# Moving the odd units of the weight-dequantization pipeline from the ScalarE conversion path to VectorE, with new semaphores

A Trainium2 kernel in raw Bass, reviewed for correctness before it was run.

## The reference

~~~python
import numpy as np
import jax
import jax.numpy as jnp
def _softmax(x, axis=-1):
    return jax.nn.softmax(x, axis=axis)
def _gelu(x):
    return jax.nn.gelu(x, approximate=True)
def _silu(x):
    return jax.nn.silu(x)
def _sigmoid(x):
    return jax.nn.sigmoid(x)
def _layernorm(x, axis=-1, eps=1e-05):
    m = jnp.mean(x, axis=axis, keepdims=True)
    v = jnp.var(x, axis=axis, keepdims=True)
    return (x - m) / jnp.sqrt(v + eps)
def _scatter_add(tgt, idx, src, axis=0):
    return tgt.at[idx].add(src)
def _segment_sum(src, seg, n):
    return jax.ops.segment_sum(src, seg, n)
kernel_name = 'mk_xattn_ffn_d1_seqx_r8_d8fa98'
def setup_inputs(seed: int=0):
    np.random.seed(seed)
    _w = jnp.asarray
    def _rec_inputs():
        import jax
        import jax.numpy as jnp
        _rk = jax.random.key(seed)
        x = 7.22e-05 + 1 * jax.random.normal(jax.random.fold_in(_rk, 1), (32, 64, 512), jnp.float32)
        _lenS = 64 - jax.random.randint(jax.random.fold_in(_rk, 7), (32,), 0, max(1, 64 // 4) + 1, jnp.int32)
        _lenS2 = 64 - jax.random.randint(jax.random.fold_in(_rk, 8), (32,), 0, max(1, 64 // 4) + 1, jnp.int32)
        _ctx_4096P = jax.random.normal(jax.random.fold_in(_rk, 11), (32, 16, 512), jnp.float32)
        _ctx_4096c = jax.random.dirichlet(jax.random.fold_in(_rk, 511), 0.3 * jnp.ones((16,), jnp.float32), (32, 64))
        _ctx_4096t = jnp.einsum('bsk,bkd->bsd', _ctx_4096c, _ctx_4096P)
        _ctx_4096t = _ctx_4096t * jax.lax.rsqrt(jnp.mean(jnp.square(_ctx_4096t)) + 1e-12) * 0.953939
        ctx_4096 = 4.13588e-05 + 0.999923 * (_ctx_4096t + 0.3 * jax.random.normal(jax.random.fold_in(_rk, 611), (32, 64, 512), jnp.float32))
        return (x, ctx_4096)
    x, ctx_4096 = _rec_inputs()
    def _L0_xattn_setup():
        import jax, jax.numpy as jnp
        import numpy as np
        import math
        D_MODEL = 128
        NHEAD = 16
        MAX_SUP = 4
        DK = D_MODEL // NHEAD
        DM = D_MODEL * MAX_SUP
        B, S = (2, 128)
        key = jax.random.key(seed)
        ks = jax.random.split(key, 12)
        std = 0.02
        inp = {'q': jax.random.normal(ks[0], (B, S, DM), jnp.float32), 'k': jax.random.normal(ks[1], (B, S, DM), jnp.float32), 'v': jax.random.normal(ks[2], (B, S, DM), jnp.float32), 'Wq': jax.random.normal(ks[3], (DM, DM), jnp.float32) * std, 'bq': jnp.zeros((DM,), jnp.float32), 'Wk': jax.random.normal(ks[4], (DM, DM), jnp.float32) * std, 'bk': jnp.zeros((DM,), jnp.float32), 'Wv': jax.random.normal(ks[5], (DM, DM), jnp.float32) * std, 'bv': jnp.zeros((DM,), jnp.float32), 'interference': jax.random.normal(ks[6], (NHEAD, MAX_SUP, MAX_SUP), jnp.float32), 'amp': jnp.ones((1,), jnp.float32), 'Wo': jax.random.normal(ks[7], (DM, DM), jnp.float32) * std, 'bo': jnp.zeros((DM,), jnp.float32)}
        return inp
    _L0_xattn_all = _L0_xattn_setup()
    _L0_xattn_in = {k: v for k, v in _L0_xattn_all.items() if k in ('Wq', 'bq', 'Wk', 'bk', 'Wv', 'bv', 'interference', 'amp', 'Wo', 'bo')}
    del _L0_xattn_all
    def _L0_ffn_setup():
        import jax, jax.numpy as jnp
        import numpy as np
        HIDDEN = 512
        INTER = 1376
        GROUP = 128
        B, S = (4, 256)
        NIB = jnp.uint32(15)
        def _pack_rows(nib):
            r = nib.reshape(-1, 8, nib.shape[-1])
            shifts = (jnp.arange(8, dtype=jnp.uint32) * 4)[None, :, None]
            return jnp.sum(r << shifts, axis=1, dtype=jnp.uint32)
        def _pack_cols(nib):
            r = nib.reshape(nib.shape[0], -1, 8)
            shifts = (jnp.arange(8, dtype=jnp.uint32) * 4)[None, None, :]
            return jnp.sum(r << shifts, axis=2, dtype=jnp.uint32)
        def _dequant(qw, qz, sc, g_idx):
            shifts = jnp.arange(8, dtype=jnp.uint32) * 4
            wq = qw[:, None, :] >> shifts[None, :, None] & NIB
            wq = wq.reshape(-1, qw.shape[1]).astype(jnp.float32)
            zq = qz[:, :, None] >> shifts[None, None, :] & NIB
            zq = zq.reshape(qz.shape[0], -1).astype(jnp.float32) + 1.0
            return sc[g_idx] * (wq - zq[g_idx])
        key = jax.random.key(seed)
        ks = jax.random.split(key, 7)
        n_groups = HIDDEN // GROUP
        n_groups_d = INTER // GROUP
        x = jax.random.normal(ks[0], (B, S, HIDDEN), jnp.float32)
        nib_w_gu = jax.random.randint(ks[1], (HIDDEN, 2 * INTER), 0, 16).astype(jnp.uint32)
        nib_z_gu = jax.random.randint(ks[2], (n_groups, 2 * INTER), 0, 15).astype(jnp.uint32)
        qweight_gu = _pack_rows(nib_w_gu)
        qzeros_gu = _pack_cols(nib_z_gu)
        scales_gu = jax.random.uniform(ks[3], (n_groups, 2 * INTER), jnp.float32, 0.005, 0.02)
        g_idx_gu = jnp.arange(HIDDEN, dtype=jnp.int32) // GROUP
        nib_w_d = jax.random.randint(ks[4], (INTER, HIDDEN), 0, 16).astype(jnp.uint32)
        nib_z_d = jax.random.randint(ks[5], (n_groups_d, HIDDEN), 0, 15).astype(jnp.uint32)
        qweight_down = _pack_rows(nib_w_d)
        qzeros_down = _pack_cols(nib_z_d)
        scales_down = jax.random.uniform(ks[6], (n_groups_d, HIDDEN), jnp.float32, 0.005, 0.02)
        g_idx_down = jnp.arange(INTER, dtype=jnp.int32) // GROUP
        return {'x': x, 'qweight_gu': qweight_gu, 'qzeros_gu': qzeros_gu, 'scales_gu': scales_gu, 'g_idx_gu': g_idx_gu, 'qweight_down': qweight_down, 'qzeros_down': qzeros_down, 'scales_down': scales_down, 'g_idx_down': g_idx_down}
    _L0_ffn_all = _L0_ffn_setup()
    _L0_ffn_in = {k: v for k, v in _L0_ffn_all.items() if k in ('qweight_gu', 'qzeros_gu', 'scales_gu', 'g_idx_gu', 'qweight_down', 'qzeros_down', 'scales_down', 'g_idx_down')}
    del _L0_ffn_all
    return {'x': x, 'ctx_4096': ctx_4096, 'L0_xattn_Wq': _L0_xattn_in['Wq'], 'L0_xattn_bq': _L0_xattn_in['bq'], 'L0_xattn_Wk': _L0_xattn_in['Wk'], 'L0_xattn_bk': _L0_xattn_in['bk'], 'L0_xattn_Wv': _L0_xattn_in['Wv'], 'L0_xattn_bv': _L0_xattn_in['bv'], 'L0_xattn_interference': _L0_xattn_in['interference'], 'L0_xattn_amp': _L0_xattn_in['amp'], 'L0_xattn_Wo': _L0_xattn_in['Wo'], 'L0_xattn_bo': _L0_xattn_in['bo'], 'L0_ffn_qweight_gu': _L0_ffn_in['qweight_gu'], 'L0_ffn_qzeros_gu': _L0_ffn_in['qzeros_gu'], 'L0_ffn_scales_gu': _L0_ffn_in['scales_gu'], 'L0_ffn_g_idx_gu': _L0_ffn_in['g_idx_gu'], 'L0_ffn_qweight_down': _L0_ffn_in['qweight_down'], 'L0_ffn_qzeros_down': _L0_ffn_in['qzeros_down'], 'L0_ffn_scales_down': _L0_ffn_in['scales_down'], 'L0_ffn_g_idx_down': _L0_ffn_in['g_idx_down']}
def reference(x, ctx_4096, L0_xattn_Wq, L0_xattn_bq, L0_xattn_Wk, L0_xattn_bk, L0_xattn_Wv, L0_xattn_bv, L0_xattn_interference, L0_xattn_amp, L0_xattn_Wo, L0_xattn_bo, L0_ffn_qweight_gu, L0_ffn_qzeros_gu, L0_ffn_scales_gu, L0_ffn_g_idx_gu, L0_ffn_qweight_down, L0_ffn_qzeros_down, L0_ffn_scales_down, L0_ffn_g_idx_down):
    import jax
    import jax.numpy as jnp
    def _L0_xattn_ref(q, k, v, Wq, bq, Wk, bk, Wv, bv, interference, amp, Wo, bo):
        import jax, jax.numpy as jnp
        import numpy as np
        import math
        D_MODEL = 128
        NHEAD = 16
        MAX_SUP = 4
        DK = D_MODEL // NHEAD
        DM = D_MODEL * MAX_SUP
        B, S = (2, 128)
        b, s, dm = q.shape
        H, M = (interference.shape[0], interference.shape[1])
        dk = dm // (H * M)
        def proj(x, W, bias):
            y = x @ W.T + bias
            y = y.reshape(b, s, H, dk, M)
            return jnp.transpose(y, (0, 2, 1, 3, 4))
        qh = proj(q, Wq, bq)
        kh = proj(k, Wk, bk)
        vh = proj(v, Wv, bv)
        def interfere(x):
            return x + 0.1 * amp[0] * jnp.einsum('bhsdi,hij->bhsdj', x, interference)
        qh, kh, vh = (interfere(qh), interfere(kh), interfere(vh))
        scores = jnp.einsum('bhqdm,bhkdm->bhqkm', qh, kh) / math.sqrt(dk)
        weights = jax.nn.softmax(scores, axis=3)
        out = jnp.einsum('bhqkm,bhkdm->bhqdm', weights, vh)
        out = jnp.transpose(out, (0, 2, 1, 3, 4)).reshape(b, s, dm)
        return out @ Wo.T + bo
    def _L0_ffn_ref(x, qweight_gu, qzeros_gu, scales_gu, g_idx_gu, qweight_down, qzeros_down, scales_down, g_idx_down):
        import jax, jax.numpy as jnp
        import numpy as np
        HIDDEN = 512
        INTER = 1376
        GROUP = 128
        B, S = (4, 256)
        NIB = jnp.uint32(15)
        def _pack_rows(nib):
            r = nib.reshape(-1, 8, nib.shape[-1])
            shifts = (jnp.arange(8, dtype=jnp.uint32) * 4)[None, :, None]
            return jnp.sum(r << shifts, axis=1, dtype=jnp.uint32)
        def _pack_cols(nib):
            r = nib.reshape(nib.shape[0], -1, 8)
            shifts = (jnp.arange(8, dtype=jnp.uint32) * 4)[None, None, :]
            return jnp.sum(r << shifts, axis=2, dtype=jnp.uint32)
        def _dequant(qw, qz, sc, g_idx):
            shifts = jnp.arange(8, dtype=jnp.uint32) * 4
            wq = qw[:, None, :] >> shifts[None, :, None] & NIB
            wq = wq.reshape(-1, qw.shape[1]).astype(jnp.float32)
            zq = qz[:, :, None] >> shifts[None, None, :] & NIB
            zq = zq.reshape(qz.shape[0], -1).astype(jnp.float32) + 1.0
            return sc[g_idx] * (wq - zq[g_idx])
        w_gu = _dequant(qweight_gu, qzeros_gu, scales_gu, g_idx_gu)
        inter = jnp.einsum('bsh,hf->bsf', x, w_gu)
        gate, up = (inter[..., :INTER], inter[..., INTER:])
        h = jax.nn.silu(gate) * up
        w_d = _dequant(qweight_down, qzeros_down, scales_down, g_idx_down)
        return jnp.einsum('bsf,fh->bsh', h, w_d)
    x = x + _L0_xattn_ref(_layernorm(x, axis=-1), ctx_4096, ctx_4096, L0_xattn_Wq, L0_xattn_bq, L0_xattn_Wk, L0_xattn_bk, L0_xattn_Wv, L0_xattn_bv, L0_xattn_interference, L0_xattn_amp, L0_xattn_Wo, L0_xattn_bo)
    x = x + _L0_ffn_ref(_layernorm(x, axis=-1), L0_ffn_qweight_gu, L0_ffn_qzeros_gu, L0_ffn_scales_gu, L0_ffn_g_idx_gu, L0_ffn_qweight_down, L0_ffn_qzeros_down, L0_ffn_scales_down, L0_ffn_g_idx_down)
    return x
_drawn_inputs = setup_inputs
def setup_inputs(seed=0):
    import zlib
    import numpy as np
    out = dict(_drawn_inputs(seed))
    spreads = {'L0_xattn_bq': (0.0, 0.8),
     'L0_xattn_bk': (0.0, 0.8),
     'L0_xattn_bv': (0.0, 0.1),
     'L0_xattn_bo': (0.0, 0.1)}
    factors = {'L0_xattn_Wq': 4.326, 'L0_xattn_Wk': 4.162}
    for name, (base, spread) in spreads.items():
        noise = np.random.default_rng([zlib.crc32(name.encode()), seed]).standard_normal(out[name].shape)
        drawn = base * np.exp(spread * noise) if base else spread * noise
        out[name] = jnp.asarray(drawn.astype(out[name].dtype))
    for name, factor in factors.items():
        out[name] = (out[name] * factor).astype(out[name].dtype)
    return out
~~~

## The kernel before

This version passed the check below.

Parts that the change does not touch are left out, as marked.

~~~python
import math
from contextlib import ExitStack
import concourse.bass as bass
from concourse import mybir
P = 128
F32 = mybir.dt.float32
F16 = mybir.dt.float16
BF16 = mybir.dt.bfloat16
I32 = mybir.dt.int32
U32 = mybir.dt.uint32
ALU = mybir.AluOpType
ACT = mybir.ActivationFunctionType
AX_X = mybir.AxisListType.X
ABSMAX = bass.bass_isa.ReduceOp.absmax
BATCH, SEQ, DM = 32, 64, 512
HEADS, SUP, DK = 16, 4, 8
INTER, GROUPS_GU, GROUPS_D = 1376, 4, 10
EPS = 1e-5
KB = DM // P
TOK = 256
TILES = TOK // P
NCHUNK = BATCH * SEQ // TOK
NB = TOK // SEQ
SLOTS = NB * HEADS // 4
FB = (INTER + P - 1) // P
UNITS = (FB + 1) // 2
VROW = 36
VCOLS = 2 * DK + 1
PAIR = 2 * KB * 2 * VCOLS
LN_SCALE = 64.0
P_SCALE = 4096.0
TOP = 14
PASSES = ((0, 0), (0, 1), (1, 0))
T_ORDER = ["x2T0", "x2T1", "cT0", "cT1", "xT0", "xT1", "oT0", "oT1"]
T_LAST = [n for n in T_ORDER if n[0] not in "cx" or n[:2] == "x2"]
T_USES = len(T_ORDER)
T_BEFORE = 2
EXTRAS = ((("cT0",), ("cT1",)), ((), ()), (("xT0",), ("xT1",)), (("oT0",), ()))
FFN_UNITS = 12 * 2 * FB + 2 * 2 * 3 * FB
PRE, EACH, TAIL = (24, 24), (24, 6, 18, 24), (12, 16, 14, 18)
BUDGET = list(PRE) + list(EACH) * NB + list(TAIL)
SLICES = len(BUDGET)
ENDS = [sum(BUDGET[:k + 1]) for k in range(SLICES)]
assert ENDS[-1] == FFN_UNITS
IN_BATCH = [[len(PRE) + len(EACH) * b + j for j in range(len(EACH))] for b in range(NB)]
AT_TAIL = [len(PRE) + len(EACH) * NB + j for j in range(len(TAIL))]
WORDER = (1, 2, 0, 3)
GU_COLS = [(h * INTER + c0, n) for h in range(2) for c0, n in ((0, 512), (512, 512), (1024, INTER - 1024))]
PIECES = [[(kb, False, c0, n) for c0, n in GU_COLS[3 * h:3 * h + 3]] for kb in range(KB) for h in range(2)]
PIECES += [[(fb, True, 0, DM) for fb in range(f0, min(f0 + 2, FB))] for f0 in range(0, FB, 2)]
DQ_UNITS = [(i, unit) for i, piece in enumerate(PIECES) for unit in piece]
ND = len(DQ_UNITS)
PARTS = 3
TICKS = ND + 5
PLACES = ["scales", "w0", "w1", "keys", "values"]
TICKS_AT = {"scales": 6, "w0": 6, "w1": 8, "keys": 10, "values": 10}
assert sum(TICKS_AT.values()) == TICKS
def ticks(place):
    before = sum(TICKS_AT[p] for p in PLACES[:PLACES.index(place)])
    return range(before, before + TICKS_AT[place])
def width(block):
    return min(P, INTER - P * block)
def reached(engine, semaphore, value):
    if isinstance(value, int) and value <= 0:
        return
    engine.wait_ge(semaphore, value)
def build(nc, x, ctx_in, Wq, bq, Wk, bk, Wv, bv, interference, amp, Wo, bo,
          qw_gu, qz_gu, sc_gu, gi_gu, qw_d, qz_d, sc_d, gi_d, out):
    with ExitStack() as stack:
        def sb(name, shape, dt):
            return stack.enter_context(nc.sbuf_tensor(name, shape, dt))
        def sem(name):
            return stack.enter_context(nc.semaphore(name))
        WT = sb("WT", [P, 4, 2, KB, DM], F16)
        WGU = sb("WGU", [P, 2, KB, 2 * INTER], F16)
        WD = sb("WD", [P, 2, FB, DM], F16)
# ... lines 77 to 145 left out
        PIECE = INTER * 4
# ... lines 147 to 166 left out
        SCW, ZW = 2 * INTER * GROUPS_GU // P, 2 * INTER // 64
# ... lines 168 to 172 left out
        bank = [stack.enter_context(nc.psum_tensor(f"bank{i}", [P, 512], F32)) for i in range(8)]
        AB, JB, GB, UB = bank[0:4], bank[4:6], bank[6], bank[7]
        MX = maxima[:, 0, 0:11]
        MR = maxima[:, 1, 0:11]
        BD = small[:, 20:31]
        PW = small[:, 31:42]
        SC = small[:, 42:53]
        IV = small[:, 53:64]
        KQ, KK, KV, KSM, KWO, KTANH, KH, KY = (small[:, 64 + i:65 + i] for i in range(8))
        T1, T2, T3, T4 = (small[:, 72 + i:73 + i] for i in range(4))
        MASK = small[:, 76:80]
        AMP = small[:, 80:81]
        NHALF = small[:, 82:83]
        BQR = small[:, 84:92]
        MXC = small[:, 92:92 + NCHUNK]
        KMASK = small[:, 104:108]
        BMASK = small[:, 108:124].rearrange("p (w v k) -> p w v k", w=2, v=2)
        MXQ, MRQ, BDQ, SCQ = (small[:, 124 + 2 * i:126 + 2 * i] for i in range(4))
        GM = small[:, 100:101]
        KEY = small[:, 101:102]
        LIFT = small[:, 102:103]
        S = {n: sem(n) for n in (
            *(f"w_loaded{w}" for w in range(4)), *(f"ctxm_loaded{c}" for c in range(NCHUNK)),
            "const_loaded", "bo_loaded", "sc_loaded", "gi_loaded", "gid_loaded", "z_loaded", "qw_loaded0", "qw_loaded1",
            "pool_const", "pool_iv", "pool_setup", "dve_setup", "gm_ready", "ident16_ready", "vv_zeroed", "sc_zeroed",
            "t_ready", "wmax_done", "wo_permuted", "fold_done", "fold_evicted", "bias_done", "bias_evicted",
            "max_ready", "max_all", "scale_ready", "whi_done", "wlo_done",
            "scw_loaded", "zw_loaded", "wide_ready", "zwide_ready", "sc_table", "z_table", "maxq_ready", "maxq_all", "scq_ready",
            "sc_high", "sc_rest", "hot_ready", "hotd_ready", "zd_ready",
            "d_int", "d_conv0", "d_conv1", "d_gathered", "d_scale", "d_scaled", "d_w", "d_hi", "d_lo",
            "x_loaded", "ctx_loaded", "v_stacked", "y_stored0", "y_stored1",
            "tr_done", "proj_done", "s_done", "pv_done", "wo_done", "g_done", "u_done", "d_done",
            "t_hi", "t_lo", "qk_evicted", "qm_ready", "v_evicted", "v_hi", "v_lo",
            "jrow_ready", "sel_ready", "max_done", "nm_turned", "nm_ready",
            "st_done", "exp_done", "p_hi", "p_lo", "o_step", "o_ready",
            "xres_ready", "x2_part", "lnx_step", "lny_step", "lnx_var", "lny_var", "lnx_rstd", "lny_rstd",
            "xln_ready", "x2ln_ready",
            "tanh_done", "g_freed", "h_ready", "h_hi", "h_lo", "y_ready")}
        tile_rows = lambda a: a.rearrange("b s n -> (b s) n").rearrange("(c t p) n -> c p t n", p=P, t=TILES)
        x_d, c_d, y_d = tile_rows(x), tile_rows(ctx_in), tile_rows(out)
        def ap(base, part, nparts, off, dims):
            a = base[part:part + nparts]
            return bass.AP(a.tensor, a.offset + off, [list(a.ap[0])] + [list(d) for d in dims])
        is_last = lambda c: isinstance(c, int) and c == NCHUNK - 1
        def t_index(c, name):
            if isinstance(c, int) and c < 0:
# ... lines 219 to 226 left out
        def v_dmas(e, c, first):
# ... lines 228 to 231 left out
            for bb in range(2):
                for q in range(2):
                    e.dma_start(ap(vv, 64 * q, 64, (2 * bb + q) * row, [(4 * row, 2), (1, row)]),
                                ap(vsb, 64 * bb, 64, q * row, [(2 * row, 2), (1, row)])).then_inc(S["v_stacked"], 16)
        def sync_chunk(e, c, first=False):
            if first:
                load_ctx(e, 1)
            if not is_last(c):
                e.wait_ge(S["xres_ready"], 2 * c + 2)
                e.wait_ge(S["xln_ready"], 2 * c + 2)
                e.dma_start(xin, x_d[c + 1]).then_inc(S["x_loaded"], 16)
            reached(e, S["pv_done"], SLOTS * c)
            v_dmas(e, c, first)
            if not first:
                store(e, c - 1)
                for t in range(TILES):
                    e.wait_ge(S[f"y_stored{t}"], 16 * c)
            if not isinstance(c, int) or c + 2 < NCHUNK:
                load_ctx(e, c + 2)
        def load_ctx(e, n):
# ... lines 252 to 297 left out
        def load_next_piece(e, i):
            e.wait_ge(S["d_int"], units_before(i - 1))
            load_piece(e, i)
        is_gu = lambda i: i < 2 * KB
        piece_loads = lambda i: 1 if is_gu(i) else len(PIECES[i])
        def load_piece(e, i):
# ... lines 304 to 310 left out
            for k, (fb, _, _, _) in enumerate(PIECES[i]):
                m = width(fb)
                e.dma_start(dst[0:m, k * DM:(k + 1) * DM],
                            bass.AP(qw_d.tensor, qw_d.offset + fb * 16 * DM, [[DM, m // 8], [0, 8], [1, DM]])
# ... lines 315 to 317 left out
        def pe_setup(e):
# ... lines 319 to 328 left out
            for i, w in enumerate(WORDER):
                e.wait_ge(S[f"w_loaded{w}"], 16)
                banks = bank[4 * (i % 2):4 * (i % 2) + 4]
                reached(e, S["fold_evicted"], i - 1)
                if i == 1:
                    e.wait_ge(S["bias_evicted"], 1)
# ... lines 335 to 338 left out
                        if w < 3:
                            mm = e.matmul(banks[cb][:, g * P:(g + 1) * P], wraw[w][:, g, cb * P:(cb + 1) * P],
                                          tmat[:, g, :], start=True, stop=True)
                        else:
                            mm = e.transpose(banks[cb][:, g * P:(g + 1) * P], wop[g][:, cb * P:(cb + 1) * P], ident[:, :])
                mm.then_inc(S["fold_done"], 1)
            e.wait_ge(S["fold_evicted"], 4)
            for t in range(TILES):
                pe_transpose_tile(e, -1, f"cT{t}", cin, S["ctx_loaded"], 16)
            pe_ticks(e, "scales")
            pe_ticks(e, "w0")
            pe_ticks(e, "w1")
        def pe_ticks(e, place):
            for n in ticks(place):
                pe_dequant(e, n - 2)
        def dq_banks(n):
            return (JB[0], JB[1]) if n % 2 == 0 else (GB, UB)
        def pe_dequant(e, n):
            if not 0 <= n < ND:
                return
            _, (blk, down, c0, cols) = DQ_UNITS[n]
            m = width(blk) if down else P
            hot, z, sc3, groups = (hot_d, z_d, sc3_d, GROUPS_D) if down else (hot_gu, z_gu, sc3_gu, GROUPS_GU)
            pick = slice(blk * P, blk * P + m)
            diff, scale = dq_banks(n)
            if n == 0:
                e.wait_ge(S["hot_ready"], 1)
                e.wait_ge(S["sc_table"], 16 * PARTS * GROUPS_GU)
                e.wait_ge(S["z_table"], 16 * GROUPS_GU)
                e.wait_ge(S["ident16_ready"], 1)
            if down and blk == 0:
                e.wait_ge(S["hotd_ready"], 1)
                e.wait_ge(S["zd_ready"], 1)
                e.wait_ge(S["sc_high"], 3)
            reached(e, S["d_scaled"], n - 1)
            e.matmul(diff[0:m, 0:cols], hot[0:groups, pick], z[0:groups, c0:c0 + cols], start=True, stop=False)
            e.wait_ge(S[f"d_conv{n % 2}"], n // 2 + 1)
            e.matmul(diff[0:m, 0:cols], ident16[0:m, 0:m], wbf[n % 2][0:m, 0:cols], start=False, stop=True).then_inc(S["d_gathered"], 1)
            reached(e, S["d_w"], n - 1)
            e.matmul(scale[0:m, 0:cols], hot[0:64 + groups, pick], sc3[0:64 + groups, c0:c0 + cols],
                     start=True, stop=True).then_inc(S["d_scale"], 1)
        def t_bank(c, name):
            if isinstance(c, int) and c < 0:
                return {"cT0": AB[2], "cT1": AB[3], "xT0": AB[0], "xT1": AB[1]}[name]
            return {"x2T0": GB, "x2T1": UB}.get(name, JB[1])
        def pe_transpose_tile(e, c, name, src, ready, count):
            tb = t_bank(c, name)
            e.wait_ge(ready, count)
            t = int(name[-1])
            for kb in range(KB):
                mm = e.transpose(tb[:, kb * P:(kb + 1) * P], src[:, t, kb * P:(kb + 1) * P], ident[:, :])
            mm.then_inc(S["tr_done"], 1)
        def pe_extras(e, c, names):
            for name in names:
                if name not in (T_LAST if is_last(c) else T_ORDER):
                    continue
                e.wait_ge(S["t_lo"], t_at(c, name) - 1)
                if name[0] == "o":
                    pe_o_transpose(e, c, 0)
                else:
                    src, ready, count = (cin, S["ctx_loaded"], 16 * (c + 2)) if name[0] == "c" else (
                        xln, S["xln_ready"], 2 * (c + 1) + int(name[-1]) + 1)
                    pe_transpose_tile(e, c, name, src, ready, count)
        def pe_project(e, w, G, jb, src):
            for g2 in range(2):
                g = 2 * G + g2
                n = 0
                for kb in range(KB):
                    for sp, mp in PASSES:
                        mm = e.matmul(jb[:, g2 * TOK:(g2 + 1) * TOK], WT[:, w, sp, kb, g * P:(g + 1) * P],
                                      src[:, mp, kb, :], start=(n == 0), stop=(n == 11))
                        n += 1
            mm.then_inc(S["proj_done"], 1)
        def pe_rows(e, w, t, jb, src, done):
            n = 0
            for kb in range(KB):
                for sp, mp in PASSES:
                    mm = e.matmul(jb[:, :], src[:, sp, kb, t * P:(t + 1) * P], WT[:, w, mp, kb, :],
                                  start=(n == 0), stop=(n == 11))
                    n += 1
# ... lines 419 to 451 left out
        def pe_keep_busy(e, k):
            units = 8 if any(k == slot[3] for slot in IN_BATCH) else BUDGET[k]
            for n in range(units):
                if n % 2 == 0:
                    e.matmul((GB, UB)[n % 4 // 2][:, :], WT[:, 0, 0, 0, 0:P], WT[:, 1, 0, 0, :], start=True, stop=True)
        def pe_chunk(e, c, first=False, last=False):
            f = None if first else c - 1
            ffn = iter(()) if first else pe_ffn(e, f)
# ... lines 460 to 474 left out
            if first:
# ... lines 476 to 484 left out
                e.wait_ge(S["t_lo"], t_at(-1, "xT1"))
                e.wait_ge(S["d_w"], ND)
            else:
                e.wait_ge(S["y_ready"], 2 * c)
# ... lines 489 to 606 left out
        def dve_lo(e, c, name):
            e.wait_ge(S["t_hi"], t_at(c, name))
            src, dst, scale = halves(c, name)
            if name.startswith("oT"):
                for b2 in range(2):
                    ins = e.scalar_tensor_tensor(dst[b2][1], src[b2], scale, dst[b2][0], ALU.mult, ALU.subtract)
            else:
                ins = e.scalar_tensor_tensor(dst[1], src, scale, dst[0], ALU.mult, ALU.subtract)
            ins.then_inc(S["t_lo"], 1)
        def ffn_slots():
# ... lines 617 to 622 left out
            d = [spent + 6 * FB, spent + 12 * FB]
            where = lambda x: min(k for k in range(SLICES) if ENDS[k] > x - 1e-6)
            return [where(v) for v in g], [where(v) for v in u], [where(v) for v in d]
        G_AT, U_AT, D_AT = ffn_slots()
        def act_setup(e):
            e.wait_ge(S["bias_done"], 1)
            e.activation(bv_row[:, :], bank[5][:, :], ACT.Copy)
            e.activation(bqk[:, :, :].rearrange("p a b -> p (a b)"), bank[4][:, 0:8], ACT.Copy).then_inc(S["bias_evicted"], 1)
            for i, w in enumerate(WORDER):
                if w == 3:
# ... lines 633 to 635 left out
                for cb in range(KB):
                    ins = e.activation(wraw[w][:, cb], bank[4 * (i % 2) + cb][:, :], ACT.Copy)
                ins.then_inc(S["fold_evicted"], 1)
                if i:
# ... lines 640 to 644 left out
            act_ticks(e, "w0")
            act_whi(e, 1)
            act_ticks(e, "w1")
        def act_permute(e):
            e.wait_ge(S["w_loaded3"], 16)
            for g in range(KB):
                for hh in range(2):
                    for j in range(2):
                        for a in range(2):
                            at = (4 * hh + 2 * j + a) * 64
                            ins = e.activation(wop[g][:, at:at + 64].rearrange("p (i q d) -> p i q d", i=KB, q=2),
                                               ap(wraw[3][:, g], 0, P, 64 * hh + 32 * a + j, [(128, KB), (2, 2), (4, 8)]), ACT.Copy)
            ins.then_inc(S["wo_permuted"], 1)
        def act_ticks(e, place):
            for n in ticks(place):
                if n % 2:
                    dequant_conv(lambda out, src: e.activation(out, src, ACT.Copy), e, n)
                act_dequant_scaled(e, n - 2)
                act_dequant_hi(e, n - 4)
        def act_whi(e, i):
            w = WORDER[i]
            e.activation(WT[:, w, 0], wraw[w], ACT.Copy, scale=SC[:, w:w + 1]).then_inc(S["whi_done"], 1)
        def act_scale_part(e, i):
            if i == 0:
                e.wait_ge(S["sc_loaded"], 16 * PARTS)
            else:
                e.wait_ge(S["sc_rest"], i)
            e.activation(sc3_d[0:96 - 32 * i, :], (scd if i == 0 else rest_d)[0:96 - 32 * i, :], ACT.Copy).then_inc(S["sc_high"], 1)
        def act_dequant_hi(e, n):
            if not 0 <= n < ND:
                return
            _, (blk, down, c0, cols) = DQ_UNITS[n]
            m = width(blk) if down else P
            dst = WD[0:m, 0, blk, :] if down else WGU[:, 0, blk, c0:c0 + cols]
            e.wait_ge(S["d_w"], n + 1)
            e.activation(dst, dq[n % 4][0:m, 0:cols], ACT.Copy).then_inc(S["d_hi"], 1)
        def act_dequant_scaled(e, n):
            if not 0 <= n < ND:
                return
            _, (blk, down, c0, cols) = DQ_UNITS[n]
            m = width(blk) if down else P
            if n == 0:
                e.wait_ge(S["scq_ready"], 1)
            e.wait_ge(S["d_gathered"], n + 1)
            reached(e, S["d_lo"], n - 3)
            e.activation(dq[n % 4][0:m, 0:cols], dq_banks(n)[0][0:m, 0:cols], ACT.Copy,
                         scale=SCQ[0:m, 1:2] if down else SCQ[0:m, 0:1]).then_inc(S["d_scaled"], 1)
        def dequant_conv(copy, e, n):
            if not 0 <= n < ND:
                return
            _, (blk, down, c0, cols) = DQ_UNITS[n]
            m = width(blk) if down else P
            e.wait_ge(S["d_int"], n + 1)
            reached(e, S["d_gathered"], n - 1)
            copy(wbf[n % 2][0:m, 0:cols], wint[n % 2][0:m, 0:cols]).then_inc(S[f"d_conv{n % 2}"], 1)
        def act_qk(e, c, i, w, G):
            e.wait_ge(S["proj_done"], 6 * c + i + 1)
            if w == 1:
                reached(e, S["p_lo"], SLOTS * c - 3 + G)
            else:
                e.wait_ge(S["qm_ready"], 4 * c + G + 1)
            if isinstance(c, int) and c == 0 and G == 0:
                e.wait_ge(S["wlo_done"], 1 if w == 1 else 4)
            for g2 in range(2):
                g = 2 * G + g2
                src = (JB if w == 0 else AB)[G][:, g2 * TOK:(g2 + 1) * TOK]
                e.activation(pring[:, G, g2 * TOK:(g2 + 1) * TOK], src, ACT.Identity,
                             bias=bqk[:, w, g:g + 1], scale=(KQ if w == 0 else KK))
                for v in range(2):
                    ins = e.activation((qm, km)[w][:, 0, NB * g:NB * g + NB, v, :], src.rearrange("p (n t) -> p n t", n=NB),
                                       ACT.Identity, bias=BMASK[:, w, v, g:g + 1], scale=KMASK[:, 2 * w + v:2 * w + v + 1])
            ins.then_inc(S["qk_evicted"], 1)
        def act_ffn(e, f, slot):
            for u in range(UNITS):
                blocks = min(2, FB - 2 * u)
                m, cols = width(2 * u), blocks * TOK
                if G_AT[u] == slot:
                    e.wait_ge(S["g_done"], UNITS * f + u + 1)
                    if u >= 2:
                        e.wait_ge(S["h_lo"], UNITS * f + u - 1)
                    e.activation(hbuf[0:m, u % 2, 0:cols], GB[0:m, 0:cols], ACT.Tanh,
                                 scale=KTANH[0:m]).then_inc(S["tanh_done"], 1)
                if U_AT[u] + 1 == slot:
                    e.wait_ge(S["h_ready"], UNITS * f + u + 1)
                    e.activation(hT[0:m, 0, 2 * u:2 * u + blocks, :].rearrange("p a t -> p (a t)"),
                                 hbuf[0:m, u % 2, 0:cols], ACT.Copy).then_inc(S["h_hi"], 1)
        def act_slot(e, c, k, first):
            if not first:
                act_ffn(e, c - 1, k)
        def act_copy_max(e, c, b):
            e.wait_ge(S["nm_turned"], NB * c + b + 1)
            e.activation(nmT[:, :], AB[0][:, 0:P], ACT.Copy).then_inc(S["nm_ready"], 1)
        def act_exp(e, c, s):
            a = s % 4
            e.wait_ge(S["st_done"], SLOTS * c + s + 1)
            reached(e, S["p_lo"], SLOTS * c + s - 3)
            e.activation(pring[:, a, :], AB[a][:, :], ACT.Exp, bias=LIFT, scale=KSM).then_inc(S["exp_done"], 1)
        def act_p_hi(e, c, s):
            a = s % 4
            e.wait_ge(S["exp_done"], SLOTS * c + s + 1)
            reached(e, S["pv_done"], SLOTS * c + 2 * (s // 2 - 1))
            e.activation(phl[:, a, 0, :], pring[:, a, :], ACT.Copy).then_inc(S["p_hi"], 1)
        def act_v_hi(e, c):
            for t in range(TILES):
                e.wait_ge(S["v_evicted"], 2 * c + t + 1)
                reached(e, S["v_stacked"], 64 * c)
                e.activation(ap(vsb[:, t], 0, P, 0, [(VROW, HEADS), (HEADS * VROW, 2), (1, 16)]),
                             pring[:, 2 + t, :].rearrange("p (h q n) -> p h q n", h=HEADS, q=2), ACT.Copy).then_inc(S["v_hi"], 1)
        def act_chunk(e, c, first=False, last=False):
            act_qk(e, c, 0, 1, 0)
            if first:
# ... lines 756 to 926 left out
        def dve_tables(e):
            e.wait_ge(S["pool_const"], 1)
            e.tensor_copy(ident16[:, :], ident[:, :]).then_inc(S["ident16_ready"], 1)
            e.wait_ge(S["scw_loaded"], 16)
            e.tensor_reduce(MXQ[:, 0:1], scw, AX_X, ALU.max, apply_absolute_value=True)
# ... lines 932 to 939 left out
            link(e, ins)
            e.tensor_scalar(zw[0:32, :], zintw[0:32, :], -1.0, -1.0, ALU.mult, ALU.add).then_inc(S["zwide_ready"], 1)
            e.wait_ge(S["sc_loaded"], 16 * PARTS)
            e.tensor_reduce(MXQ[0:GROUPS_D, 1:2], scd[0:GROUPS_D, :], AX_X, ALU.max, apply_absolute_value=True).then_inc(S["maxq_ready"], 1)
        def dve_hot_gu(e):
# ... lines 945 to 947 left out
            link(e, e.tensor_scalar(g, h, 0.0, float(GROUPS_GU), ALU.is_lt, ALU.mult))
            link(e, e.tensor_tensor(h, h, g, ALU.add))
            link(e, e.tensor_scalar(h, h, 0.0, float(GROUPS_GU - 1), ALU.max, ALU.min))
            e.tensor_scalar(hot_gu[0:96, :], h, GM[0:96], None, ALU.is_equal).then_inc(S["hot_ready"], 1)
            e.wait_ge(S["maxq_all"], 1)
            link(e, e.tensor_scalar(BDQ, MRQ, 16.0, 1e-30, ALU.mult, ALU.max))
            link(e, e.tensor_scalar(BDQ.bitcast(I32), BDQ.bitcast(I32), 0x7F800000, None, ALU.bitwise_and))
            e.tensor_scalar(SCQ.bitcast(I32), BDQ.bitcast(I32), -1.0, float((254 + TOP) << 23), ALU.mult, ALU.add).then_inc(S["scq_ready"], 1)
        def dve_hot_d(e):
            h, g = hot_f[0:96, :], gidx_d[0:96, :]
            e.wait_ge(S["gid_loaded"], 16)
            link(e, e.tensor_copy(h, g.bitcast(I32)))
            link(e, e.tensor_scalar(g, h, 0.0, float(GROUPS_D), ALU.is_lt, ALU.mult))
            link(e, e.tensor_tensor(h, h, g, ALU.add))
            link(e, e.tensor_scalar(h, h, 0.0, float(GROUPS_D - 1), ALU.max, ALU.min))
            e.tensor_scalar(hot_d[0:96, :], h, GM[0:96], None, ALU.is_equal).then_inc(S["hotd_ready"], 1)
        def dve_ticks(e, place):
            for n in ticks(place):
                dve_dequant_int(e, n)
                dve_dequant_w(e, n - 3)
        def dve_zeros_d(e):
            e.wait_ge(S["z_loaded"], 16)
            for k in range(8):
                ins = e.tensor_scalar(ap(zint_d, 0, GROUPS_D, k, [(8, DM // 8)]), zraw_d[0:GROUPS_D, :], 4 * k, 15,
                                      ALU.logical_shift_right, ALU.bitwise_and)
            link(e, ins)
            e.tensor_scalar(z_d[0:GROUPS_D, 0:DM], zint_d[0:GROUPS_D, 0:DM], -1.0, -1.0, ALU.mult, ALU.add).then_inc(S["zd_ready"], 1)
        def dve_dequant_int(e, n):
            if not 0 <= n < ND:
                return
            i, (blk, down, c0, cols) = DQ_UNITS[n]
            m = width(blk) if down else P
            if n == units_before(i):
                earlier = sum(piece_loads(k) for k in range(i % 2, i + 1, 2))
                e.wait_ge(S[f"qw_loaded{i % 2}"], 16 * earlier)
            reached(e, S[f"d_conv{n % 2}"], n // 2)
            at_col = (blk % 2) * DM if down else c0 % INTER
            e.tensor_scalar(wint[n % 2][0:m, 0:cols], qw_st[i % 2][0:m, at_col:at_col + cols],
                            smalli[0:m, 1:2].bitcast(U32), 15,
                            ALU.logical_shift_right, ALU.bitwise_and).then_inc(S["d_int"], 1)
        def dve_dequant_w(e, n):
            if not 0 <= n < ND:
                return
            _, (blk, down, c0, cols) = DQ_UNITS[n]
            m = width(blk) if down else P
            w = dq[n % 4][0:m, 0:cols]
            e.wait_ge(S["d_scaled"], n + 1)
            e.wait_ge(S["d_scale"], n + 1)
            e.tensor_tensor(w, w, dq_banks(n)[1][0:m, 0:cols], ALU.mult).then_inc(S["d_w"], 1)
        def ln_stats(e, which, c, t, src):
            k, step = t + (2 if which == "y" else 0), S[f"ln{which}_step"]
            e.bn_stats(stats[:, k, :], src).then_inc(step, 1)
            e.wait_ge(step, 4 * c + 2 * t + 1)
            e.memset(T4, 0.0)
            e.bn_aggr(mv[:, k, :], stats[:, k, :]).then_inc(step, 1)
            e.wait_ge(step, 4 * c + 2 * t + 2)
            e.tensor_scalar(vareps[:, k:k + 1], mv[:, k, 1:2], EPS, LN_SCALE ** -2, ALU.add, ALU.mult).then_inc(S[f"ln{which}_var"], 1)
        def ln_apply(e, which, c, t, src, done):
            k = t + (2 if which == "y" else 0)
            e.wait_ge(S[f"ln{which}_rstd"], 2 * c + t + 1)
            e.tensor_scalar(xln[:, t, :], src, mv[:, k, 0:1], rstd[:, k:k + 1], ALU.subtract, ALU.mult).then_inc(done, 1)
        def dve_mask(e, c, n, w, G):
            e.wait_ge(S["qk_evicted"], 4 * c + n + 1)
            dst = (qm, km)[w][:, :, 8 * G:8 * G + 8]
            src = pring[:, G, :].rearrange("p (n t) -> p n t", n=8)
            for v in range(2):
                mk = MASK[:, 2 * w + v:2 * w + v + 1]
                ins = e.scalar_tensor_tensor(dst[:, 1, :, v, :], src, mk, dst[:, 0, :, v, :], ALU.mult, ALU.subtract)
            ins.then_inc(S["qm_ready"], 1)
        def dve_o(e, c, p):
# ... lines 1018 to 1020 left out
            e.wait_ge(S["o_step"], SLOTS // 2 * c + p + 1)
            if p in (0, 4) and not (isinstance(c, int) and c == 0):
                e.wait_ge(S["tr_done"], t_at(c - 1, f"oT{p // 4}"))
            for j in range(2):
# ... lines 1025 to 1028 left out
        def dve_ffn(e, f, slot):
            for u in range(UNITS):
                blocks = min(2, FB - 2 * u)
                m, cols = width(2 * u), blocks * TOK
                hb = hbuf[0:m, u % 2, 0:cols]
                if G_AT[u] == slot:
                    e.wait_ge(S["tanh_done"], UNITS * f + u + 1)
                    e.scalar_tensor_tensor(hb, hb, 1.0, GB[0:m, 0:cols], ALU.add, ALU.mult).then_inc(S["g_freed"], 1)
                if U_AT[u] == slot:
                    e.wait_ge(S["u_done"], UNITS * f + u + 1)
                    e.wait_ge(S["g_freed"], UNITS * f + u + 1)
                    e.scalar_tensor_tensor(hb, hb, KH[0:m], UB[0:m, 0:cols], ALU.mult, ALU.mult).then_inc(S["h_ready"], 1)
            for t in range(TILES):
                if D_AT[t] == slot:
                    e.wait_ge(S["d_done"], 2 * f + t + 1)
                    if is_last(f):
                        e.wait_ge(S[f"y_stored{t}"], 16 * f)
                    e.scalar_tensor_tensor(yout[:, t, :], (GB, UB)[t][:, :], KY, x2[:, t, :], ALU.mult, ALU.add).then_inc(S["y_ready"], 1)
        def dve_slot(e, c, k, first):
            if not first:
# ... lines 1049 to 1062 left out
        def dve_v(e, c, t, turn):
            e.wait_ge(S["proj_done"], 6 * c + turn)
            reached(e, S["p_lo"], SLOTS * c - 1 + t)
            e.scalar_tensor_tensor(pring[:, 2 + t, :], AB[2 + t][:, :], KV, bv_row[:, :], ALU.mult, ALU.add).then_inc(S["v_evicted"], 1)
        def dve_v_lo(e, c):
            for t in range(TILES):
                e.wait_ge(S["v_hi"], 2 * c + t + 1)
                e.tensor_tensor(ap(vsb[:, t], 0, P, 18, [(VROW, HEADS), (HEADS * VROW, 2), (1, 16)]),
                                pring[:, 2 + t, :].rearrange("p (h q n) -> p h q n", h=HEADS, q=2),
                                ap(vsb[:, t], 0, P, 0, [(VROW, HEADS), (HEADS * VROW, 2), (1, 16)]), ALU.subtract).then_inc(S["v_lo"], 1)
        def dve_chunk(e, c, first=False, last=False):
            if first:
                for t in range(TILES):
# ... lines 1076 to 1130 left out
            for t in range(TILES):
                e.wait_ge(S["wo_done"], 2 * c + t + 1)
                e.wait_ge(S["xres_ready"], 2 * c + t + 1)
                e.scalar_tensor_tensor(x2[:, t, :], JB[t][:, :], KWO, xres[:, t, :], ALU.mult, ALU.add).then_inc(S["x2_part"], 1)
                e.wait_ge(S["x2_part"], 2 * c + t + 1)
                ln_stats(e, "y", c, t, x2[:, t, :])
# ... lines 1137 to 1166 left out
            e.partition_all_reduce(MRQ, MXQ, P, ABSMAX).then_inc(S["maxq_all"], 1)
            e.wait_ge(S["sc_high"], 1)
            e.tensor_tensor(rest_d[0:96, :], scd[0:96, :], sc3_d[0:96, :], ALU.subtract).then_inc(S["sc_rest"], 1)
            e.wait_ge(S["sc_high"], 2)
            e.tensor_tensor(rest_d[0:64, :], rest_d[0:64, :], sc3_d[0:64, :], ALU.subtract).then_inc(S["sc_rest"], 1)
            e.wait_ge(S["max_ready"], 1)
            e.partition_all_reduce(MR, MX, P, ABSMAX).then_inc(S["max_all"], 1)
            pool_ln(e, "x", 0)
            pool_ticks(e, "scales")
            e.wait_ge(S["fold_done"], 4)
            e.memset(vv_words, 0.0).then_inc(S["vv_zeroed"], 1)
            pool_ticks(e, "w0")
            pool_ticks(e, "w1")
        def pool_ticks(e, place):
            for n in ticks(place):
                if n % 2 == 0:
                    dequant_conv(e.tensor_copy, e, n)
                pool_dequant_lo(e, n - 5)
        def pool_dequant_lo(e, n):
            if not 0 <= n < ND:
                return
            _, (blk, down, c0, cols) = DQ_UNITS[n]
            m = width(blk) if down else P
            hi, lo = ((WD[0:m, i, blk, :] if down else WGU[:, i, blk, c0:c0 + cols]) for i in range(2))
            e.wait_ge(S["d_hi"], n + 1)
            e.tensor_tensor(lo, dq[n % 4][0:m, 0:cols], hi, ALU.subtract).then_inc(S["d_lo"], 1)
        def pool_ln(e, which, c):
            for t in range(TILES):
                k = t + (2 if which == "y" else 0)
                e.wait_ge(S[f"ln{which}_var"], 2 * c + t + 1)
                e.tensor_tensor(rstd[:, k:k + 1], vareps[:, k:k + 1], NHALF, ALU.pow).then_inc(S[f"ln{which}_rstd"], 1)
        def pool_xres(e, c):
            for t in range(TILES):
                e.tensor_tensor(xres[:, t, :], xin[:, t, :], bo_row[:, :], ALU.add).then_inc(S["xres_ready"], 1)
        def pool_ffn(e, f, slot):
            for u in range(UNITS):
                if U_AT[u] + 1 == slot:
                    blocks = min(2, FB - 2 * u)
                    m, cols = width(2 * u), blocks * TOK
                    flat = lambda i: hT[0:m, i, 2 * u:2 * u + blocks, :].rearrange("p a t -> p (a t)")
                    e.wait_ge(S["h_hi"], UNITS * f + u + 1)
                    e.tensor_tensor(flat(1), hbuf[0:m, u % 2, 0:cols], flat(0), ALU.subtract).then_inc(S["h_lo"], 1)
        def pool_slot(e, c, k, first):
            if not first:
                pool_ffn(e, c - 1, k)
        def pool_p_lo(e, c, s):
            a = s % 4
            e.wait_ge(S["p_hi"], SLOTS * c + s + 1)
            e.tensor_tensor(phl[:, a, 1, :], pring[:, a, :], phl[:, a, 0, :], ALU.subtract).then_inc(S["p_lo"], 1)
        def pool_chunk(e, c, first=False, last=False):
            if first:
                pool_ticks(e, "keys")
# ... lines 1219 to 1257 left out
        def _(pe):
            pe_setup(pe)
            pe_chunk(pe, 0, first=True)
            pe.wait_ge(S["d_lo"], ND)
            with pe.Fori(1, NCHUNK - 1, 2) as c:
                pe_chunk(pe, c)
# ... lines 1264 to 1271 left out
        def _(act):
            act_setup(act)
            act_chunk(act, 0, first=True)
            act.wait_ge(S["d_lo"], ND)
            with act.Fori(1, NCHUNK - 1, 2) as c:
                act_chunk(act, c)
# ... lines 1278 to 1303 left out
_INS = ["x", "ctx_4096", "L0_xattn_Wq", "L0_xattn_bq", "L0_xattn_Wk", "L0_xattn_bk", "L0_xattn_Wv", "L0_xattn_bv",
# ... lines 1305 to 1307 left out
def kernel(**inputs):
# ... lines 1309 to 1313 left out
    for name in _INS:
        a = np.ascontiguousarray(inputs[name])
        arrays[f"in_{name}"] = a
        args.append(nc.dram_tensor(f"in_{name}", a.shape, mybir.dt.from_np(a.dtype), kind="ExternalInput").ap())
    out = nc.dram_tensor("out_y", (BATCH, SEQ, DM), F32, kind="ExternalOutput").ap()
# ... lines 1319 to 1322 left out
~~~

## The change

The change takes the conversion and scaling of the odd dequantization units off ScalarE. For those units PE gathers only the negated zero points into PSUM, and VectorE adds the unpacked nibbles to them straight from `wint`. VectorE then applies the power-of-two factor and the gathered scale in one `scalar_tensor_tensor`. Even units keep the path of GpSimd conversion, identity matmul and ScalarE scaling. Semaphores that count only one parity (`d_conv`, `d_zeros`, `d_sub`, `d_gathered`, `d_scaled`) are now waited on with `n // 2`.

~~~diff
--- before.py
+++ after.py
@@ -198,9 +198,9 @@
             "t_ready", "wmax_done", "wo_permuted", "fold_done", "fold_evicted", "bias_done", "bias_evicted",
             "max_ready", "max_all", "scale_ready", "whi_done", "wlo_done",
             "scw_loaded", "zw_loaded", "wide_ready", "zwide_ready", "sc_table", "z_table", "maxq_ready", "maxq_all", "scq_ready",
             "sc_high", "sc_rest", "hot_ready", "hotd_ready", "zd_ready",
-            "d_int", "d_conv0", "d_conv1", "d_gathered", "d_scale", "d_scaled", "d_w", "d_hi", "d_lo",
+            "d_int", "d_conv", "d_zeros", "d_sub", "d_gathered", "d_scale", "d_scaled", "d_w", "d_hi", "d_lo",
             "x_loaded", "ctx_loaded", "v_stacked", "y_stored0", "y_stored1",
             "tr_done", "proj_done", "s_done", "pv_done", "wo_done", "g_done", "u_done", "d_done",
             "t_hi", "t_lo", "qk_evicted", "qm_ready", "v_evicted", "v_hi", "v_lo",
             "jrow_ready", "sel_ready", "max_done", "nm_turned", "nm_ready",
@@ -350,8 +350,9 @@
             pe_ticks(e, "w1")
         def pe_ticks(e, place):
             for n in ticks(place):
                 pe_dequant(e, n - 2)
+        on_vector = lambda n: n % 2 == 1
         def dq_banks(n):
             return (JB[0], JB[1]) if n % 2 == 0 else (GB, UB)
         def pe_dequant(e, n):
             if not 0 <= n < ND:
@@ -369,12 +370,16 @@
             if down and blk == 0:
                 e.wait_ge(S["hotd_ready"], 1)
                 e.wait_ge(S["zd_ready"], 1)
                 e.wait_ge(S["sc_high"], 3)
-            reached(e, S["d_scaled"], n - 1)
-            e.matmul(diff[0:m, 0:cols], hot[0:groups, pick], z[0:groups, c0:c0 + cols], start=True, stop=False)
-            e.wait_ge(S[f"d_conv{n % 2}"], n // 2 + 1)
-            e.matmul(diff[0:m, 0:cols], ident16[0:m, 0:m], wbf[n % 2][0:m, 0:cols], start=False, stop=True).then_inc(S["d_gathered"], 1)
+            reached(e, S["d_sub" if on_vector(n) else "d_scaled"], n // 2)
+            if on_vector(n):
+                e.matmul(diff[0:m, 0:cols], hot[0:groups, pick], z[0:groups, c0:c0 + cols],
+                         start=True, stop=True).then_inc(S["d_zeros"], 1)
+            else:
+                e.matmul(diff[0:m, 0:cols], hot[0:groups, pick], z[0:groups, c0:c0 + cols], start=True, stop=False)
+                e.wait_ge(S["d_conv"], n // 2 + 1)
+                e.matmul(diff[0:m, 0:cols], ident16[0:m, 0:m], wbf[n % 2][0:m, 0:cols], start=False, stop=True).then_inc(S["d_gathered"], 1)
             reached(e, S["d_w"], n - 1)
             e.matmul(scale[0:m, 0:cols], hot[0:64 + groups, pick], sc3[0:64 + groups, c0:c0 + cols],
                      start=True, stop=True).then_inc(S["d_scale"], 1)
         def t_bank(c, name):
@@ -656,10 +661,8 @@
                                                ap(wraw[3][:, g], 0, P, 64 * hh + 32 * a + j, [(128, KB), (2, 2), (4, 8)]), ACT.Copy)
             ins.then_inc(S["wo_permuted"], 1)
         def act_ticks(e, place):
             for n in ticks(place):
-                if n % 2:
-                    dequant_conv(lambda out, src: e.activation(out, src, ACT.Copy), e, n)
                 act_dequant_scaled(e, n - 2)
                 act_dequant_hi(e, n - 4)
         def act_whi(e, i):
             w = WORDER[i]
@@ -678,15 +681,15 @@
             dst = WD[0:m, 0, blk, :] if down else WGU[:, 0, blk, c0:c0 + cols]
             e.wait_ge(S["d_w"], n + 1)
             e.activation(dst, dq[n % 4][0:m, 0:cols], ACT.Copy).then_inc(S["d_hi"], 1)
         def act_dequant_scaled(e, n):
-            if not 0 <= n < ND:
+            if not 0 <= n < ND or on_vector(n):
                 return
             _, (blk, down, c0, cols) = DQ_UNITS[n]
             m = width(blk) if down else P
             if n == 0:
                 e.wait_ge(S["scq_ready"], 1)
-            e.wait_ge(S["d_gathered"], n + 1)
+            e.wait_ge(S["d_gathered"], n // 2 + 1)
             reached(e, S["d_lo"], n - 3)
             e.activation(dq[n % 4][0:m, 0:cols], dq_banks(n)[0][0:m, 0:cols], ACT.Copy,
                          scale=SCQ[0:m, 1:2] if down else SCQ[0:m, 0:1]).then_inc(S["d_scaled"], 1)
         def dequant_conv(copy, e, n):
@@ -694,10 +697,10 @@
                 return
             _, (blk, down, c0, cols) = DQ_UNITS[n]
             m = width(blk) if down else P
             e.wait_ge(S["d_int"], n + 1)
-            reached(e, S["d_gathered"], n - 1)
-            copy(wbf[n % 2][0:m, 0:cols], wint[n % 2][0:m, 0:cols]).then_inc(S[f"d_conv{n % 2}"], 1)
+            reached(e, S["d_gathered"], n // 2)
+            copy(wbf[n % 2][0:m, 0:cols], wint[n % 2][0:m, 0:cols]).then_inc(S["d_conv"], 1)
         def act_qk(e, c, i, w, G):
             e.wait_ge(S["proj_done"], 6 * c + i + 1)
             if w == 1:
                 reached(e, S["p_lo"], SLOTS * c - 3 + G)
@@ -962,8 +965,9 @@
             link(e, e.tensor_scalar(h, h, 0.0, float(GROUPS_D - 1), ALU.max, ALU.min))
             e.tensor_scalar(hot_d[0:96, :], h, GM[0:96], None, ALU.is_equal).then_inc(S["hotd_ready"], 1)
         def dve_ticks(e, place):
             for n in ticks(place):
+                dve_dequant_sub(e, n - 3)
                 dve_dequant_int(e, n)
                 dve_dequant_w(e, n - 3)
         def dve_zeros_d(e):
             e.wait_ge(S["z_loaded"], 16)
@@ -979,20 +983,35 @@
             m = width(blk) if down else P
             if n == units_before(i):
                 earlier = sum(piece_loads(k) for k in range(i % 2, i + 1, 2))
                 e.wait_ge(S[f"qw_loaded{i % 2}"], 16 * earlier)
-            reached(e, S[f"d_conv{n % 2}"], n // 2)
+            reached(e, S["d_sub" if on_vector(n) else "d_conv"], n // 2)
             at_col = (blk % 2) * DM if down else c0 % INTER
             e.tensor_scalar(wint[n % 2][0:m, 0:cols], qw_st[i % 2][0:m, at_col:at_col + cols],
                             smalli[0:m, 1:2].bitcast(U32), 15,
                             ALU.logical_shift_right, ALU.bitwise_and).then_inc(S["d_int"], 1)
+        def dve_dequant_sub(e, n):
+            if not 0 <= n < ND or not on_vector(n):
+                return
+            _, (blk, down, c0, cols) = DQ_UNITS[n]
+            m = width(blk) if down else P
+            e.wait_ge(S["d_zeros"], n // 2 + 1)
+            reached(e, S["d_lo"], n - 3)
+            e.scalar_tensor_tensor(dq[n % 4][0:m, 0:cols], wint[n % 2][0:m, 0:cols], 1.0,
+                                   dq_banks(n)[0][0:m, 0:cols], ALU.mult, ALU.add).then_inc(S["d_sub"], 1)
         def dve_dequant_w(e, n):
             if not 0 <= n < ND:
                 return
             _, (blk, down, c0, cols) = DQ_UNITS[n]
             m = width(blk) if down else P
             w = dq[n % 4][0:m, 0:cols]
-            e.wait_ge(S["d_scaled"], n + 1)
+            if on_vector(n):
+                e.wait_ge(S["d_sub"], n // 2 + 1)
+                e.wait_ge(S["d_scale"], n + 1)
+                e.scalar_tensor_tensor(w, w, SCQ[0:m, 1:2] if down else SCQ[0:m, 0:1],
+                                       dq_banks(n)[1][0:m, 0:cols], ALU.mult, ALU.mult).then_inc(S["d_w"], 1)
+                return
+            e.wait_ge(S["d_scaled"], n // 2 + 1)
             e.wait_ge(S["d_scale"], n + 1)
             e.tensor_tensor(w, w, dq_banks(n)[1][0:m, 0:cols], ALU.mult).then_inc(S["d_w"], 1)
         def ln_stats(e, which, c, t, src):
             k, step = t + (2 if which == "y" else 0), S[f"ln{which}_step"]
@@ -1178,9 +1197,9 @@
             pool_ticks(e, "w0")
             pool_ticks(e, "w1")
         def pool_ticks(e, place):
             for n in ticks(place):
-                if n % 2 == 0:
+                if not on_vector(n):
                     dequant_conv(e.tensor_copy, e, n)
                 pool_dequant_lo(e, n - 5)
         def pool_dequant_lo(e, n):
             if not 0 <= n < ND:
~~~

## The check

The check is the build for the chip, then a run in the instruction-level simulator with its race detector on. The run must end, and the outputs must be finite and agree with the reference within bounds. The ways it can end:

A. it passes
B. a data race: two accesses to the same memory (SBUF, PSUM or DRAM) that nothing orders, a PSUM bank conflict among them
C. a semaphore race: a wait that different increments can meet, or an increment or clear that is not ordered with a wait and can change what the wait sees
D. deadlock or hang: instructions wait on each other for ever, whether the build finds the cycle, the simulator stops, or the run times out
E. NaN or inf turns up in an output or on the way
F. wrong values: finite, but they differ from the reference by more than the check allows
G. a read of memory that was never written or still holds another tile's data, or an access out of bounds
H. the build refuses the kernel: no space, an operand or instruction that the hardware rules do not allow, or a check of the builder such as low-precision accumulation
I. the chip stops the program with an error

## The review, before the run

There are 24 gate/up units and 11 down units, so ND = 35 and there are 40 ticks. Tick n runs the following on each engine:
- DVE: `sub(n-3)`, `int(n)`, `w(n-3)`
- PE: `pe_dequant(n-2)`
- ACT: `scaled(n-2)`, `hi(n-4)`
- Pool: `conv(n)` for even n, `lo(n-5)`

**Reuse of `wint` (least trust).** `wint[n % 2]` has two slots. For odd n, its reader is now `dve_dequant_sub` on the same in-order engine that refills it. The refill waits with `reached(e, S["d_sub" if on_vector(n) else "d_conv"], n // 2)`. For odd n this requires the subs of units 1, 3, ..., n-2 to be complete.

`dve_ticks` calls `dve_dequant_sub(e, n - 3)`, and subtracting 3 flips the parity. At an odd tick the call therefore gets an even unit and returns. `sub(n-2)` is issued only at tick n+1, after `int(n)`.

With numbers, DVE goes through the first ticks like this:
- Ticks 0 and 1: the slot-reuse waits of `int(0)` and `int(1)` have no positive value.
- Tick 2: `int(2)` waits for `d_conv` ≥ 1, which Pool's `conv(0)` supplies.
- Tick 3: `sub(0)` returns because unit 0 is even. `int(3)` then waits for `d_sub` ≥ 1.

The only increment of `d_sub` is the `.then_inc(S["d_sub"], 1)` in `dve_dequant_sub`. Its first execution is `sub(1)` at tick 4, on DVE, behind the blocked wait. No other engine increments it.

All of this lies inside `ticks("scales")`, which is 0 to 5, so every run reaches it. In the old code the release was `d_conv1` from ACT's `conv(1)` at ACT tick 1, so DVE never waited on itself.

**How the stall spreads.** PE can issue unit 1's zeros and raise `d_zeros`. Unit 2's scale matmul then needs `d_w` ≥ 1, but `w(0)` sits after `int(3)` in tick 3. ACT's `hi(0)` also waits for `d_w`, Pool's `lo(0)` waits for `d_hi`, and the kernel stops.

**Other counts, found consistent.**
- Diff bank: an odd n waits for `d_sub` ≥ n//2 and an even n for `d_scaled` ≥ n//2. Both mean that unit n-2 has been read.
- Scale bank: `d_w` ≥ n-1 still covers unit n-2.
- `wbf[0]`: `d_gathered` ≥ n//2 covers the previous even unit, and `d_conv` ≥ n//2+1 matches PE's wait.
- `dq[n % 4]`: ACT scaled and DVE sub both wait for `d_lo` ≥ n-3.
- `w(n)` after `sub(n)` on DVE waits for `d_sub` ≥ n//2+1.

**A second doubt.** `dve_dequant_sub` reads `wint` written by DVE's own `int(n)` and has no wait on `d_int`. For unit 1, `d_zeros` does not depend on `int(1)`. The Trainium skill's page "VectorE: DVE Perf Modes" says that same-engine program order does not make a read after write safe. A detector might object here, but the first such read is `sub(1)`, which never executes.

**PSUM.** The odd pair GB/UB and the even pair JB[0]/JB[1] are separate banks. DVE reads GB only after `d_zeros`. The new instructions take one PSUM input each, within the limit of one in the skill page "PSUM — Partial Sum Buffer". The odd matmul is a complete group with `start=True, stop=True`.

**Numerics.** Nibble minus (zero + 1) is a small exact integer. SCQ is a power of two, so moving its multiply to VectorE changes nothing. DVE reads SCQ after `w(0)`, whose `d_scaled` came from ACT after `scq_ready`.

**Build.** There is one semaphore more than before. `wint` was already read as an integer source by the conversion copies.

Chances: A 1%, B 2%, C 0.5%, D 95%, E 0.3%, F 0.4%, G 0.3%, H 0.4%, I 0.1%.

Forecast: D

## The result

The version deadlocked.

~~~text
DeadlockException: Deadlock detected!
simulate(): machine quiescent with 43 timeline(s) still parked — deadlock:
  core 0 I-105: parked on SemWait { wait: SyncWait { sync_type: semaphore, id: 154, ant_name: Some("d_int"), wait_mode: sem_ge_imm, wait_value: Some(6), wait_reg: None }, receive_overhead_ns: 0 }
  core 0 I-353: parked on DeviceAcquire { device: Engine { engine: PE, component: WAIT_STAGE }, role: OTHER, parts: DeviceParts { mask: 65535, mode: 0 } }
  core 0 I-353: parked on SemWait { wait: SyncWait { sync_type: semaphore, id: 161, ant_name: Some("d_w"), wait_mode: sem_ge_imm, wait_value: Some(1), wait_reg: None }, receive_overhead_ns: 29 }
  core 0 I-355: parked on DeviceAcquire { device: Engine { engine: PE, component: WAIT_STAGE }, role: OTHER, parts: DeviceParts { mask: 65535, mode: 0 } }
  core 0 I-357: parked on DeviceAcquire { device: Engine { engine: PE, component: WAIT_STAGE }, role: OTHER, parts: DeviceParts { mask: 65535, mode: 0 } }
  core 0 I-359: parked on DeviceAcquire { device: Engine { engine: PE, component: WAIT_STAGE }, role: OTHER, parts: DeviceParts { mask: 65535, mode: 0 } }
  core 0 I-361: parked on DeviceAcquire { device: Engine { engine: PE, component: WAIT_STAGE }, role: OTHER, parts: DeviceParts { mask: 65535, mode: 0 } }
  core 0 I-363: parked on DeviceAcquire { device: Engine { engine: PE, component: WAIT_STAGE }, role: OTHER, parts: DeviceParts { mask: 65535, mode: 0 } }
  core 0 I-365: parked on DeviceAcquire { device: Engine { engine: PE, component: WAIT_STAGE }, role: OTHER, parts: DeviceParts { mask: 65535, mode: 0 } }
  core 0 I-367: parked on DeviceAcquire { device: Engine { engine: PE, component: WAIT_STAGE }, role: OTHER, parts: DeviceParts { mask: 65535, mode: 0 } }
  core 0 I-385: 
~~~

## The repair

A later version passed the same check. Against the failing version:

~~~diff
--- before.py
+++ after.py
@@ -960,19 +960,19 @@
             h, g = hot_f[0:96, :], gidx_d[0:96, :]
             e.wait_ge(S["gid_loaded"], 16)
             link(e, e.tensor_copy(h, g.bitcast(I32)))
             link(e, e.tensor_scalar(g, h, 0.0, float(GROUPS_D), ALU.is_lt, ALU.mult))
             link(e, e.tensor_tensor(h, h, g, ALU.add))
             link(e, e.tensor_scalar(h, h, 0.0, float(GROUPS_D - 1), ALU.max, ALU.min))
             e.tensor_scalar(hot_d[0:96, :], h, GM[0:96], None, ALU.is_equal).then_inc(S["hotd_ready"], 1)
         def dve_ticks(e, place):
             for n in ticks(place):
-                dve_dequant_sub(e, n - 3)
+                dve_dequant_sub(e, n - 2)
                 dve_dequant_int(e, n)
                 dve_dequant_w(e, n - 3)
         def dve_zeros_d(e):
             e.wait_ge(S["z_loaded"], 16)
             for k in range(8):
                 ins = e.tensor_scalar(ap(zint_d, 0, GROUPS_D, k, [(8, DM // 8)]), zraw_d[0:GROUPS_D, :], 4 * k, 15,
                                       ALU.logical_shift_right, ALU.bitwise_and)
             link(e, ins)
             e.tensor_scalar(z_d[0:GROUPS_D, 0:DM], zint_d[0:GROUPS_D, 0:DM], -1.0, -1.0, ALU.mult, ALU.add).then_inc(S["zd_ready"], 1)
@@ -988,18 +988,19 @@
             at_col = (blk % 2) * DM if down else c0 % INTER
             e.tensor_scalar(wint[n % 2][0:m, 0:cols], qw_st[i % 2][0:m, at_col:at_col + cols],
                             smalli[0:m, 1:2].bitcast(U32), 15,
                             ALU.logical_shift_right, ALU.bitwise_and).then_inc(S["d_int"], 1)
         def dve_dequant_sub(e, n):
             if not 0 <= n < ND or not on_vector(n):
                 return
             _, (blk, down, c0, cols) = DQ_UNITS[n]
             m = width(blk) if down else P
+            e.wait_ge(S["d_int"], n + 1)
             e.wait_ge(S["d_zeros"], n // 2 + 1)
             reached(e, S["d_lo"], n - 3)
             e.scalar_tensor_tensor(dq[n % 4][0:m, 0:cols], wint[n % 2][0:m, 0:cols], 1.0,
                                    dq_banks(n)[0][0:m, 0:cols], ALU.mult, ALU.add).then_inc(S["d_sub"], 1)
         def dve_dequant_w(e, n):
             if not 0 <= n < ND:
                 return
             _, (blk, down, c0, cols) = DQ_UNITS[n]
             m = width(blk) if down else P
~~~

## Which parts matter

Each of these was run through the same check:

- only the part of the repair at lines 969 to 969 (from `dve_dequant_sub(e, n - 3)`) of the failing version: failed with a data race ("RaceCondition: Single-core race (core 0) / READ(arena) without proper synchronization with prior op WRITE(arena) which is DVE instruction #142, but this READ is only synchronized with DVE instructions through #141. / Prior Instruction I-7178 : DVE TensorScalarPtr out=[dt.uint32@arena_set+24128:[[29600, 128], [1, 512]]] in=[dt.uint32@arena_set+21376:[[29600, 128], [1, 512]], dt.uint32@smalli_set+1:[[8, 128], [1, 1]], 15] op0=AluOpType.logical_shift_right reverse0=False op1=AluOpType.bitwise_and reverse1=False apply_transpose=False is_tensor_scalar_addr=Fa")
- only the part of the repair at lines 997 to 997 (from `e.wait_ge(S["d_zeros"], n // 2 + 1)`) of the failing version: deadlocked, as before

## Why

**The fault.** Two lines disagree about when an odd unit's `wint` slot is given back. In `dve_dequant_int` the refill waits with `reached(e, S["d_sub" if on_vector(n) else "d_conv"], n // 2)`. In `dve_ticks` the reader that raises `d_sub` is issued by `dve_dequant_sub(e, n - 3)`, ahead of `dve_dequant_int(e, n)`.

Subtracting 3 flips the parity. At an odd tick n the call gets an even unit and returns, so the subtraction of unit n-2 comes only at tick n+1. The refill at tick n needs it already done.

**Code order on DVE.**
- Ticks 0 to 2 emit `int(0)`, `int(1)` and `int(2)`. Of their slot-reuse waits on `d_conv` or `d_sub`, only that of `int(2)` has a positive value, `d_conv` at 1, which GpSimd's conversion of unit 0 supplies.
- Tick 3 calls `sub(0)`, which returns. Then comes the waiter, `int(3)`, on `d_sub` at 1. After it comes `w(0)`.
- Tick 4 holds `sub(1)`, the first instruction to raise `d_sub`.

The waiter stands before the holder in one engine's stream. Nothing else raises `d_sub`, so DVE waits for itself.

**The tool's lines.** `d_int` stops at 3 and `d_w` at 0.
- PE gets through units 0 and 1. In unit 2 it passes `d_scaled` at 1 and `d_conv` at 2, then meets `reached(e, S["d_w"], n - 1)` with value 1. That matches I-353.
- I-105 waits for `d_int` at 6. That fits `e.wait_ge(S["d_int"], units_before(i - 1))` for piece 3, since each gate/up piece has three units. Odd units no longer have a conversion, so no conversion waits for 6.

The printed list is cut off and does not show DVE's own entry.

**The repair.** Two lines matter, and each part was run.

`dve_dequant_sub(e, n - 2)` removes the deadlock. At odd tick n it issues `sub(n-2)` just before `int(n)`, whose wait asks for exactly that. At tick 3, `sub(1)` needs `d_zeros` at 1. PE raises that after unit 0, with no wait on `d_w` or `d_sub`. This line alone no longer deadlocked; it failed with a data race.

`e.wait_ge(S["d_int"], n + 1)` removes that race. `sub(n)` reads `wint[n % 2]`, which `int(n)` wrote on the same engine. For unit 1, its wait on `d_zeros` comes from a matmul that does not read `wint`, issued before PE has waited on `d_w`, and its wait on `d_lo` has no positive value, so neither orders the two. In the old path the conversion engine waited on `d_int`; the new reader had dropped that wait. The race text names the writer as a DVE shift-and-mask into a uint32 output, which is what `int` emits.

This second line has nothing to do with the deadlock. Run alone it deadlocked as before, because it sits in a `sub` that is never reached. It supplies an order that was missing. The two lines together pass.

**Not settled.** The printed race text does not show which unit's read was reported first. The failing run shows no race, because no subtraction executed. Other placements of the subtraction were not run.

## On a chip

The deadlock would hang a chip as well: by the code the only increments of `d_sub` stand behind a wait on it in the same in-order engine, and the Trainium skill's page "Debugging Trainium Hangs" lists unsatisfiable semaphore waits as a cause of hangs. Whether the race would corrupt data on a chip is not shown: by the code at least one other DVE instruction stands between the write and the read, and only the detector is seen to object.

## The review in hindsight

The review was right, and the deciding step was "subtracting 3 flips the parity". Writing out ticks 0 to 4 then put `int(3)` before `sub(1)` in one stream. Checking that "No other engine increments it" closed the last way out.

The PE part of the predicted spread was confirmed too. It said that PE would stop at unit 2's scale matmul on `d_w` ≥ 1, which is the wait printed for I-353. The waits predicted for ACT's `hi(0)` and Pool's `lo(0)` are not in the printed part of the list.

The "second doubt", that `dve_dequant_sub` reads `wint` with no wait on `d_int`, was also real. The run with only the `n - 2` line failed with a data race there, and the repair adds that wait. The review ranked the two correctly: the deadlock comes first and hides the race.

## What to carry to other kernels

When work moves from one engine to another, redo every wait on its buffers. A slot that another engine used to release may now be released by the refilling engine itself, so the release must be issued before the refill that waits for it. Where a stage handles only one parity, write out the first few ticks with real unit numbers, because an odd offset in the schedule makes the call do nothing on the ticks of that same parity. Once the deadlock is cured, look for the next fault behind it: a reader moved onto the writer's own engine still needs a wait or an explicit drain that orders it after the write, such as a wait on the producer's semaphore. Program order alone did not satisfy the race detector here, and it does not by itself make such a read safe on a chip.
